# A change to a kernel

A Trainium2 kernel in raw Bass. Each change is traced through the code before it is run; then its result is given, and at the end why.

## The kernel

This version passes the check below.

~~~python
from contextlib import ExitStack
import concourse.bass as bass
from concourse import mybir
F32 = mybir.dt.float32
F32R = mybir.dt.float32r
ALU = mybir.AluOpType
ACT = mybir.ActivationFunctionType
AX = mybir.AxisListType
P = 128
PAIR = 2
EPS = 1e-5
RING = 4
WARM_UP = 8
def flamingo_block(nc, x, ctx_in, g_xattn, g_ffn, gate_w, up_w, down_w, fc1_w, fc2_w, expert_w,
                   ln_gamma, ln_beta, out):
    BATCH, TOK, HID = x.shape
    INNER = up_w.shape[1]
    LAT = fc1_w.shape[1]
    NE = gate_w.shape[1]
    KH = HID // P
    KI = INNER // P
    KL = LAT // P
    GROUPS = BATCH // PAIR
    GT = PAIR * TOK
    UPS = KI // PAIR
    HALF = HID // 2
    SCALE = float(TOK) ** -0.5
    assert TOK == P and HID == 512 and GT * PAIR == 512 and NE == 8
    assert KL * HID == KI // 2 * GT
    def nth(n, b):
        return PAIR * n + b + 1
    def is_first(g):
        return isinstance(g, int) and g == 0
    def is_second(g):
        return isinstance(g, int) and g == 1
    stack = ExitStack()
    with stack:
        def sb(name, shape, dt=F32):
            return stack.enter_context(nc.sbuf_tensor(name, shape, dt))
        def bank(name):
            return stack.enter_context(nc.psum_tensor(name, [P, 512], F32))
        def sem(name):
            return stack.enter_context(nc.semaphore(name))
        up_bank = [bank("up_bank0"), bank("up_bank1")]
        down_bank = [bank("down_bank0"), bank("down_bank1")]
        routed_banks = stack.enter_context(nc.psum_tensor("routed_banks", [P, 2, 512], F32))
        ctx_bank = bank("ctx_bank")
        tok_bank = bank("tok_bank")
        xs = sb("xs", [P, BATCH, HID])
        ctx = sb("ctx", [P, PAIR, HID])
        v_hi = sb("v_hi", [P, PAIR, HID], F32R)
        v_lo = sb("v_lo", [P, PAIR, HID], F32R)
        ctxT_hi = sb("ctxT_hi", [P, PAIR, KH, TOK], F32R)
        ctxT_lo = sb("ctxT_lo", [P, PAIR, KH, TOK], F32R)
        qT_hi = sb("qT_hi", [P, PAIR, KH, TOK], F32R)
        qT_lo = sb("qT_lo", [P, PAIR, KH, TOK], F32R)
        normed = sb("normed", [P, PAIR, HID])
        hT_hi = sb("hT_hi", [P, KH, GT], F32R)
        hT_lo = sb("hT_lo", [P, KH, GT], F32R)
        act2 = sb("act2", [P, 2, PAIR, GT])
        act2_hi = sb("act2_hi", [P, KI, GT], F32R)
        act2_lo = sb("act2_lo", [P, KI, GT], F32R)
        fc1T_hi, latW_hi = (act2_hi[:, at * KI // 2:(at + 1) * KI // 2, :].rearrange("p (l a) t -> p l (a t)", l=KL)
                            for at in range(2))
        fc1T_lo, latW_lo = (act2_lo[:, at * KI // 2:(at + 1) * KI // 2, :].rearrange("p (l a) t -> p l (a t)", l=KL)
                            for at in range(2))
        y = sb("y", [P, PAIR, HID])
        probs = sb("probs", [P, PAIR, TOK])
        probs_hi = sb("probs_hi", [P, PAIR, TOK], F32R)
        probs_lo = sb("probs_lo", [P, PAIR, TOK], F32R)
        raw = sb("raw", [P, RING, 1024])
        raw_expert = sb("raw_expert", [P, KL * LAT])
        up_hi = sb("up_hi", [P, UPS, KH, PAIR * P], F32R)
        up_lo = sb("up_lo", [P, UPS, KH, PAIR * P], F32R)
        down_hi = sb("down_hi", [P, KI, HID], F32R)
        down_lo = sb("down_lo", [P, KI, HID], F32R)
        W_hi = sb("W_hi", [P, KH, 2, HALF + NE], F32R)
        W_lo = sb("W_lo", [P, KH, 2, HALF + NE], F32R)
        expert_hi = sb("expert_hi", [P, KL, LAT], F32R)
        expert_lo = sb("expert_lo", [P, KL, LAT], F32R)
        fc2_hi = sb("fc2_hi", [P, KL, HID], F32R)
        fc2_lo = sb("fc2_lo", [P, KL, HID], F32R)
        gate = sb("gate", [P, KH, NE])
        gamma = sb("gamma", [P, HID])
        beta = sb("beta", [P, HID])
        gates = sb("gates", [P, 2])
        ident = sb("ident", [P, P])
        neg_half = sb("neg_half", [P, 1])
        LNS = ("x", "x1", "y")
        stats = {k: sb(f"stats_{k}", [P, PAIR, 6]) for k in LNS}
        moments = {k: sb(f"moments_{k}", [P, PAIR, 2]) for k in LNS}
        rstd = {k: sb(f"rstd_{k}", [P, PAIR, 1]) for k in LNS}
        neg_max = sb("neg_max", [P, PAIR, 1])
        exp_sum = sb("exp_sum", [P, PAIR, 1])
        exp_inv = sb("exp_inv", [P, PAIR, 1])
        row_max = sb("row_max", [P, PAIR, 1])
        top8 = sb("top8", [P, PAIR, 8])
        route = sb("route", [P, PAIR])
        x_loaded = [sem(f"x_loaded{b}") for b in range(PAIR)]
        ctx_loaded = [sem(f"ctx_loaded{b}") for b in range(PAIR)]
        gates_loaded = sem("gates_loaded")
        gate_loaded = sem("gate_loaded")
        affine_loaded = sem("affine_loaded")
        PIECES = ["fc1", "fc2", "up0", "up1", "up2", "up3"] + [f"down{j}" for j in range(UPS)]
        raw_loaded = {k: sem(f"{k}_loaded") for k in PIECES + ["expert"]}
        out_stored = sem("out_stored")
        waits_passed = sem("waits_passed")
        ident_zeroed = sem("ident_zeroed")
        ident_ready = sem("ident_ready")
        half_ready = sem("half_ready")
        tanh_ready = sem("tanh_ready")
        affine_ready = sem("affine_ready")
        hi_ready = {k: sem(f"{k}_hi_ready") for k in PIECES[1:] + ["expert"]}
        lo_ready = {k: sem(f"{k}_lo_ready") for k in PIECES[1:] + ["expert"]}
        gate_hi_ready = sem("gate_hi_ready")
        gate_lo_ready = sem("gate_lo_ready")
        fc1T_made = sem("fc1T_made")
        fc1T_hi_ready = sem("fc1T_hi_ready")
        fc1T_lo_ready = sem("fc1T_lo_ready")
        latW_made = sem("latW_made")
        latW_hi_ready = sem("latW_hi_ready")
        latW_lo_ready = sem("latW_lo_ready")
        W_made = sem("W_made")
        W_hi_ready = sem("W_hi_ready")
        W_lo_ready = sem("W_lo_ready")
        stats_ready = {k: sem(f"stats_{k}_ready") for k in LNS}
        moments_ready = {k: sem(f"moments_{k}_ready") for k in LNS}
        var_ready = {k: sem(f"var_{k}_ready") for k in LNS}
        rstd_ready = {k: sem(f"rstd_{k}_ready") for k in LNS}
        q_ready = sem("q_ready")
        v_hi_ready = sem("v_hi_ready")
        v_lo_ready = sem("v_lo_ready")
        ctxT_made = sem("ctxT_made")
        ctxT_hi_ready = sem("ctxT_hi_ready")
        ctxT_lo_ready = sem("ctxT_lo_ready")
        qT_made = sem("qT_made")
        qT_hi_ready = sem("qT_hi_ready")
        qT_lo_ready = sem("qT_lo_ready")
        scores_made = sem("scores_made")
        row_max_ready = sem("row_max_ready")
        neg_max_ready = sem("neg_max_ready")
        exp_ready = sem("exp_ready")
        exp_inv_ready = sem("exp_inv_ready")
        probs_ready = sem("probs_ready")
        probs_hi_ready = sem("probs_hi_ready")
        probs_lo_ready = sem("probs_lo_ready")
        attended = sem("attended")
        x1_ready = sem("x1_ready")
        h_ready = sem("h_ready")
        hT_made = sem("hT_made")
        hT_hi_ready = sem("hT_hi_ready")
        hT_lo_ready = sem("hT_lo_ready")
        up_made = sem("up_made")
        relu_ready = sem("relu_ready")
        square_ready = sem("square_ready")
        act2_hi_ready = sem("act2_hi_ready")
        act2_lo_ready = sem("act2_lo_ready")
        top_ready = sem("top_ready")
        route_ready = sem("route_ready")
        routed_made = sem("routed_made")
        scaled_ready = sem("scaled_ready")
        down_made = sem("down_made")
        y_ready = sem("y_ready")
        x1_beta_ready = sem("x1_beta_ready")
        y_gamma_ready = sem("y_gamma_ready")
        out_ready = sem("out_ready")
        def flat(t, *at):
            v = t[(slice(None),) + at]
            return v.rearrange("p a b -> p (a b)") if len(v.shape) == 3 else v
        def slot(k, size):
            return raw[:, PIECES.index(k) % RING, 0:size]
        piece = {
            "fc1": (fc1_w.rearrange("(k p) l -> p k l", p=P), slot("fc1", KH * LAT), None, None),
            "expert": (expert_w.rearrange("(k p) l -> p k l", p=P), raw_expert[:],
                       flat(expert_hi), flat(expert_lo)),
            "fc2": (fc2_w.rearrange("(k p) n -> p k n", p=P), slot("fc2", KL * HID), flat(fc2_hi), flat(fc2_lo)),
        }
        for j in range(UPS):
            piece[f"up{j}"] = (up_w.rearrange("(k p) i -> p k i", p=P)[:, :, j * PAIR * P:(j + 1) * PAIR * P],
                               slot(f"up{j}", KH * PAIR * P), flat(up_hi, j), flat(up_lo, j))
            piece[f"down{j}"] = (down_w.rearrange("(k p) n -> p k n", p=P)[:, PAIR * j:PAIR * (j + 1), :],
                                 slot(f"down{j}", PAIR * HID), flat(down_hi, slice(PAIR * j, PAIR * (j + 1))),
                                 flat(down_lo, slice(PAIR * j, PAIR * (j + 1))))
        def f32(ap):
            return ap.bitcast(F32)
        def turned_ctx_bank(n, b):
            if is_second(n):
                return down_bank[b]
            return up_bank[0] if is_first(n) and b else ctx_bank
        def turned_q_bank(n, b):
            return up_bank[1] if is_first(n) and b else tok_bank
        def turned_h_bank(n, b):
            return ctx_bank if is_first(n) and b else tok_bank
        W_bank = [routed_banks[:, 0, :], routed_banks[:, 1, :], down_bank[0][:], down_bank[1][:]]
        def W_halves(t, c):
            return t[:, c, :, 0:HALF]
        def halves(ap):
            return ap.rearrange("p (a n) -> p a n", a=2)
        def tokens(b):
            return slice(b * TOK, (b + 1) * TOK)
        def wait_apart(engine, on, value):
            engine.wait_ge(on, value)
            engine.sem_inc(waits_passed, 1)
        block = stack.enter_context(nc.Block())
        @block.sync
        def _(sp):
            def load_x(n, b):
                if not is_first(n):
                    sp.wait_ge(stats_ready["x"], nth(n, b) - PAIR)
                sp.dma_start(xs[:, PAIR * n + b, :], x[PAIR * n + b]).then_inc(x_loaded[b], 16)
            def load_ctx(n, b):
                if not is_first(n):
                    sp.wait_ge(v_hi_ready, nth(n, b) - PAIR)
                    sp.wait_ge(v_lo_ready, nth(n, b) - PAIR)
                    sp.wait_ge(ctxT_made, nth(n, b) - PAIR)
                sp.dma_start(ctx[:, b, :], ctx_in[PAIR * n + b]).then_inc(ctx_loaded[b], 16)
            def load_piece(k):
                at = 0 if k == "expert" else PIECES.index(k)
                if at >= RING:
                    before = PIECES[at - RING]
                    if before == "fc1":
                        sp.wait_ge(fc1T_made, KL)
                    else:
                        sp.wait_ge(hi_ready[before], 1)
                        sp.wait_ge(lo_ready[before], 1)
                src, dst, _, _ = piece[k]
                sp.dma_start(dst.rearrange("p (k n) -> p k n", k=src.shape[1]), src).then_inc(raw_loaded[k], 16)
            def store(g, b):
                sp.wait_ge(out_ready, nth(g, b))
                sp.dma_start(out[PAIR * g + b], xs[:, PAIR * g + b, :]).then_inc(out_stored, 16)
            load_x(0, 0)
            load_ctx(0, 0)
            load_x(0, 1)
            load_ctx(0, 1)
            load_piece("fc1")
            for g_at, g_in in enumerate((g_xattn, g_ffn)):
                sp.dma_start(gates[:, g_at:g_at + 1], g_in.rearrange("(a d) -> a d", a=1).to_broadcast([P, 1])
                             ).then_inc(gates_loaded, 16)
            load_piece("expert")
            load_piece("fc2")
            load_piece("up0")
            for b in range(PAIR):
                load_ctx(1, b)
            load_piece("up1")
            for b in range(PAIR):
                load_x(1, b)
            sp.dma_start(gate[:], gate_w.rearrange("(k p) e -> p k e", p=P)).then_inc(gate_loaded, 16)
            load_piece("up2")
            for t, src in ((gamma, ln_gamma), (beta, ln_beta)):
                sp.dma_start(t[:], src.rearrange("(a d) -> a d", a=1).to_broadcast([P, HID])
                             ).then_inc(affine_loaded, 16)
            for k in PIECES[5:]:
                load_piece(k)
            with sp.Fori(0, GROUPS - 2) as g:
                for b in range(PAIR):
                    sp.wait_ge(stats_ready["x"], PAIR * g + b + 1 + PAIR)
                    sp.dma_start(xs[:, PAIR * g + 2 * PAIR + b, :], x[PAIR * g + 2 * PAIR + b]
                                 ).then_inc(x_loaded[b], 16)
                    load_ctx(g + 2, b)
                for b in range(PAIR):
                    store(g, b)
            for g in range(GROUPS - 2, GROUPS):
                for b in range(PAIR):
                    store(g, b)
            sp.wait_ge(out_stored, 16 * BATCH)
        @block.tensor
        def _(pe):
            def product(to, parts, first, last):
                mm = None
                for at, (a_hi, a_lo, b_hi, b_lo) in enumerate(parts):
                    begins, ends = first and at == 0, last and at == len(parts) - 1
                    pe.matmul(to, a_hi, b_hi, start=begins, stop=False)
                    pe.matmul(to, a_hi, b_lo, start=False, stop=False)
                    mm = pe.matmul(to, a_lo, b_hi, start=False, stop=ends)
                return mm
            def transposed(to, src, made):
                for k in range(KH):
                    mm = pe.transpose(to[:, k * P:(k + 1) * P], src[:, k * P:(k + 1) * P], ident[:])
                mm.then_inc(made, 1)
            def keep_warm(free_bank, count):
                for _ in range(count):
                    pe.matmul(free_bank[:, 0:P], ident[:], ident[:], start=True, stop=True)
            def transpose_ctx(n, b):
                pe.wait_ge(ctx_loaded[b], 16 * (n + 1))
                if is_second(n):
                    pe.wait_ge(exp_ready, nth(n, b) - PAIR)
                elif not is_first(n):
                    pe.wait_ge(ctxT_lo_ready if b else x1_ready, nth(n, b) - 1)
                transposed(turned_ctx_bank(n, b), ctx[:, b, :], ctxT_made)
            def transpose_q(n, b):
                pe.wait_ge(q_ready, nth(n, b))
                if not is_first(n):
                    pe.wait_ge(qT_lo_ready if b else hT_lo_ready, nth(n, b) - 1)
                transposed(turned_q_bank(n, b), normed[:, b, :], qT_made)
            def scores(n, b):
                pe.wait_ge(qT_lo_ready, nth(n, b))
                pe.wait_ge(ctxT_lo_ready, nth(n, b))
                if not isinstance(n, int) or n > 1:
                    pe.wait_ge(y_ready, nth(n, b) - 2 * PAIR)
                elif n == 1:
                    pe.wait_ge(W_lo_ready, 3 + b)
                product(down_bank[b][:, 0:TOK],
                        [(qT_hi[:, b, k, :], qT_lo[:, b, k, :], ctxT_hi[:, b, k, :], ctxT_lo[:, b, k, :])
                         for k in range(KH)], True, True).then_inc(scores_made, 1)
            def attend(n, b):
                pe.wait_ge(probs_lo_ready, nth(n, b))
                pe.wait_ge(v_lo_ready, nth(n, b))
                pe.wait_ge(v_hi_ready, nth(n, b))
                if b:
                    pe.wait_ge(x1_ready, nth(n, b) - 1)
                elif is_second(n):
                    pe.wait_ge(hT_lo_ready, PAIR)
                else:
                    pe.wait_ge(ctxT_lo_ready, nth(n, b) + 1)
                product(ctx_bank[:], [(probs_hi[:, b, :], probs_lo[:, b, :], v_hi[:, b, :], v_lo[:, b, :])],
                        True, True).then_inc(attended, 1)
            def transpose_h(n, b):
                pe.wait_ge(h_ready, nth(n, b))
                if b and is_first(n):
                    pe.wait_ge(x1_ready, nth(n, b))
                elif b:
                    pe.wait_ge(hT_lo_ready, nth(n, b) - 1)
                else:
                    pe.wait_ge(qT_lo_ready, nth(n, b) + 1)
                transposed(turned_h_bank(n, b), normed[:, b, :], hT_made)
            def transpose_fc1(c):
                pe.wait_ge(raw_loaded["fc1"], 16)
                for k in range(KH):
                    mm = pe.transpose(routed_banks[:, c, k * P:(k + 1) * P],
                                      raw[:, 0, k * LAT + c * P:k * LAT + (c + 1) * P], ident[:])
                mm.then_inc(fc1T_made, 1)
            def fc1_expert(c):
                pe.wait_ge(fc1T_lo_ready, KL)
                pe.wait_ge(qT_lo_ready if c else ctxT_lo_ready, PAIR)
                pe.wait_ge(hi_ready["expert"], 1)
                pe.wait_ge(lo_ready["expert"], 1)
                product(up_bank[c][:],
                        [(expert_hi[:, k, c * P:(c + 1) * P], expert_lo[:, k, c * P:(c + 1) * P],
                          fc1T_hi[:, k, :], fc1T_lo[:, k, :]) for k in range(KL)], True, True
                        ).then_inc(latW_made, 1)
            def make_W(c):
                pe.wait_ge(latW_lo_ready, KL)
                pe.wait_ge(hi_ready["fc2"], 1)
                pe.wait_ge(lo_ready["fc2"], 1)
                if c >= 2:
                    pe.wait_ge(ctxT_lo_ready, nth(1, c - 2))
                product(W_bank[c],
                        [(latW_hi[:, k, c * P:(c + 1) * P], latW_lo[:, k, c * P:(c + 1) * P],
                          fc2_hi[:, k, :], fc2_lo[:, k, :]) for k in range(KL)], True, True
                        ).then_inc(W_made, 1)
            def up(g, j):
                if j == 0:
                    pe.wait_ge(hT_lo_ready, nth(g, PAIR - 1))
                if not is_first(g) or j >= 2:
                    pe.wait_ge(relu_ready, UPS * g + j + 1 - 2)
                elif j == 0:
                    pe.wait_ge(latW_lo_ready, KL)
                pe.wait_ge(hi_ready[f"up{j}"], 1)
                pe.wait_ge(lo_ready[f"up{j}"], 1)
                for c in range(PAIR):
                    mm = product(up_bank[j % 2][:, c * GT:(c + 1) * GT],
                                 [(up_hi[:, j, k, c * P:(c + 1) * P], up_lo[:, j, k, c * P:(c + 1) * P],
                                   hT_hi[:, k, :], hT_lo[:, k, :]) for k in range(KH)], True, True)
                mm.then_inc(up_made, 1)
            def routed(g, b):
                if b == 0:
                    pe.wait_ge(W_lo_ready, KH)
                    pe.wait_ge(gate_lo_ready, 1)
                if b or not is_first(g):
                    pe.wait_ge(scaled_ready, nth(g, b) - 1)
                for a, size in enumerate((HALF + NE, HALF)):
                    mm = product(routed_banks[:, a, 0:size],
                                 [(hT_hi[:, k, tokens(b)], hT_lo[:, k, tokens(b)],
                                   W_hi[:, k, a, 0:size], W_lo[:, k, a, 0:size]) for k in range(KH)], True, True)
                mm.then_inc(routed_made, 1)
            def down(g, b, half, scores_read=None):
                if half == 0:
                    pe.wait_ge(exp_ready, scores_read)
                for j in range(half * UPS // 2, (half + 1) * UPS // 2):
                    pe.wait_ge(act2_lo_ready, UPS * g + j + 1)
                    pe.wait_ge(hi_ready[f"down{j}"], 1)
                    pe.wait_ge(lo_ready[f"down{j}"], 1)
                    mm = product(down_bank[b][:],
                                 [(act2_hi[:, i, tokens(b)], act2_lo[:, i, tokens(b)],
                                   down_hi[:, i, :], down_lo[:, i, :]) for i in range(PAIR * j, PAIR * (j + 1))],
                                 j == 0, j == UPS - 1)
                if half == 1:
                    mm.then_inc(down_made, 1)
            def both(g):
                n = g + 1
                up(g, 0)
                if not is_first(g):
                    transpose_ctx(n, 0)
                up(g, 1)
                if not is_first(g):
                    transpose_ctx(n, 1)
                up(g, 2)
                up(g, 3)
                transpose_q(n, 0)
                routed(g, 0)
                transpose_q(n, 1)
                scores(n, 0)
                routed(g, 1)
                scores(n, 1)
                attend(n, 0)
                down(g, 0, 0, nth(n, 0))
                attend(n, 1)
                down(g, 0, 1)
                transpose_h(n, 0)
                down(g, 1, 0, nth(n, 1))
                transpose_h(n, 1)
                down(g, 1, 1)
            pe.wait_ge(ident_ready, 1)
            keep_warm(up_bank[0], WARM_UP)
            transpose_ctx(0, 0)
            transpose_q(0, 0)
            transpose_ctx(0, 1)
            transpose_fc1(0)
            transpose_q(0, 1)
            scores(0, 0)
            transpose_fc1(1)
            scores(0, 1)
            pe.wait_ge(qT_lo_ready, PAIR)
            keep_warm(tok_bank, 2)
            attend(0, 0)
            fc1_expert(0)
            attend(0, 1)
            fc1_expert(1)
            transpose_ctx(1, 0)
            transpose_ctx(1, 1)
            transpose_h(0, 0)
            make_W(0)
            make_W(1)
            transpose_h(0, 1)
            make_W(2)
            make_W(3)
            both(0)
            with pe.Fori(1, GROUPS - 1) as g:
                both(g)
            g = GROUPS - 1
            for j in range(UPS):
                up(g, j)
            for b in range(PAIR):
                routed(g, b)
                pe.wait_ge(y_ready, nth(g, b) - PAIR)
                down(g, b, 0, BATCH)
                down(g, b, 1)
        @block.scalar
        def _(act):
            def copied(to, src, ready):
                act.activation(to, src, ACT.Identity).then_inc(ready, 1)
            def split_hi(k):
                act.wait_ge(raw_loaded[k], 16)
                copied(piece[k][2], piece[k][1], hi_ready[k])
            def ctxT_hi_part(n, b):
                act.wait_ge(ctxT_made, nth(n, b))
                if not is_first(n):
                    act.wait_ge(scores_made, nth(n, b) - PAIR)
                copied(flat(ctxT_hi, b), turned_ctx_bank(n, b)[:], ctxT_hi_ready)
            def qT_hi_part(n, b):
                act.wait_ge(qT_made, nth(n, b))
                if not is_first(n):
                    act.wait_ge(scores_made, nth(n, b) - PAIR)
                copied(flat(qT_hi, b), turned_q_bank(n, b)[:], qT_hi_ready)
            def v_hi_part(n, b):
                act.wait_ge(ctx_loaded[b], 16 * (n + 1))
                if not is_first(n):
                    act.wait_ge(attended, nth(n, b) - PAIR)
                copied(v_hi[:, b, :], ctx[:, b, :], v_hi_ready)
            def exponentials(n, b):
                act.wait_ge(neg_max_ready, nth(n, b))
                if not is_first(n):
                    act.wait_ge(probs_lo_ready, nth(n, b) - PAIR)
                act.activation(probs[:, b, :], down_bank[b][:, 0:TOK], ACT.Exp, bias=neg_max[:, b, :], scale=SCALE,
                               accum_out=exp_sum[:, b, :]).then_inc(exp_ready, 1)
            def hT_hi_part(n, b):
                act.wait_ge(hT_made, nth(n, b))
                if not is_first(n):
                    act.wait_ge(routed_made, nth(n, b) - PAIR)
                copied(hT_hi[:, :, tokens(b)], turned_h_bank(n, b)[:].rearrange("p (k t) -> p k t", k=KH),
                       hT_hi_ready)
            def relu_squared(g, j):
                at = act2[:, j % 2, :, :].rearrange("p a t -> p (a t)")
                act.wait_ge(up_made, UPS * g + j + 1)
                if not is_first(g) or j >= 2:
                    act.wait_ge(act2_lo_ready, UPS * g + j + 1 - 2)
                act.activation(at, up_bank[j % 2][:], ACT.Relu).then_inc(relu_ready, 1)
                act.wait_ge(relu_ready, UPS * g + j + 1)
                if j == 0 and not is_first(g):
                    act.wait_ge(down_made, PAIR * g)
                act.activation(flat(act2_hi, slice(PAIR * j, PAIR * (j + 1))), at, ACT.Square
                               ).then_inc(act2_hi_ready, 1)
                act.wait_ge(act2_hi_ready, UPS * g + j + 1)
                act.activation(at, at, ACT.Square).then_inc(square_ready, 1)
            def scaled(g, b):
                act.wait_ge(routed_made, nth(g, b))
                act.wait_ge(route_ready, nth(g, b))
                if not is_first(g):
                    act.wait_ge(out_ready, nth(g, b) - PAIR)
                act.activation(halves(y[:, b, :]), routed_banks[:, :, 0:HALF], ACT.Identity, scale=route[:, b:b + 1]
                               ).then_inc(scaled_ready, 1)
            def fc1T_hi_part(c):
                act.wait_ge(fc1T_made, c + 1)
                copied(fc1T_hi[:, c, :], routed_banks[:, c, :], fc1T_hi_ready)
            def latW_hi_part(c):
                act.wait_ge(latW_made, c + 1)
                copied(latW_hi[:, c, :], up_bank[c][:], latW_hi_ready)
            def both(g):
                n = g + 1
                relu_squared(g, 0)
                if not is_first(g):
                    ctxT_hi_part(n, 0)
                    v_hi_part(n, 0)
                if is_first(g):
                    split_hi("up3")
                relu_squared(g, 1)
                if not is_first(g):
                    ctxT_hi_part(n, 1)
                    v_hi_part(n, 1)
                relu_squared(g, 2)
                if is_first(g):
                    split_hi("down0")
                relu_squared(g, 3)
                qT_hi_part(n, 0)
                if is_first(g):
                    split_hi("down1")
                    split_hi("down2")
                scaled(g, 0)
                qT_hi_part(n, 1)
                if is_first(g):
                    split_hi("down3")
                exponentials(n, 0)
                scaled(g, 1)
                exponentials(n, 1)
                hT_hi_part(n, 0)
                hT_hi_part(n, 1)
            ctxT_hi_part(0, 0)
            v_hi_part(0, 0)
            qT_hi_part(0, 0)
            ctxT_hi_part(0, 1)
            v_hi_part(0, 1)
            qT_hi_part(0, 1)
            fc1T_hi_part(0)
            act.wait_ge(gates_loaded, 32)
            act.activation(gates[:], gates[:], ACT.Tanh).then_inc(tanh_ready, 1)
            split_hi("expert")
            exponentials(0, 0)
            fc1T_hi_part(1)
            split_hi("fc2")
            exponentials(0, 1)
            split_hi("up0")
            latW_hi_part(0)
            split_hi("up1")
            latW_hi_part(1)
            hT_hi_part(0, 0)
            ctxT_hi_part(1, 0)
            ctxT_hi_part(1, 1)
            split_hi("up2")
            hT_hi_part(0, 1)
            v_hi_part(1, 0)
            v_hi_part(1, 1)
            for c in range(KH):
                act.wait_ge(W_made, c + 1)
                copied(W_halves(W_hi, c), halves(W_bank[c]), W_hi_ready)
            act.wait_ge(affine_loaded, 32)
            act.wait_ge(tanh_ready, 1)
            for t in (gamma, beta):
                act.activation(t[:], t[:], ACT.Identity, scale=gates[:, 1:2]).then_inc(affine_ready, 1)
            both(0)
            with act.Fori(1, GROUPS - 1) as g:
                both(g)
            g = GROUPS - 1
            for j in range(UPS):
                relu_squared(g, j)
            for b in range(PAIR):
                scaled(g, b)
        @block.vector
        def _(dve):
            def rest(to, whole, hi, ready):
                dve.tensor_tensor(to, whole, f32(hi), ALU.subtract).then_inc(ready, 1)
            def split_lo(k):
                dve.wait_ge(hi_ready[k], 1)
                rest(piece[k][3], piece[k][1], piece[k][2], lo_ready[k])
            def layernorm_stats(k, src, g, b):
                dve.bn_stats(stats[k][:, b, :], src).then_inc(stats_ready[k], 1)
                wait_apart(dve, stats_ready[k], nth(g, b))
                dve.bn_aggr(moments[k][:, b, :], stats[k][:, b, :]).then_inc(moments_ready[k], 1)
                dve.wait_ge(moments_ready[k], nth(g, b))
                dve.tensor_scalar(rstd[k][:, b, :], moments[k][:, b, 1:2], EPS, None, ALU.add
                                  ).then_inc(var_ready[k], 1)
            def q_stats(n, b):
                wait_apart(dve, x_loaded[b], 16 * (n + 1))
                layernorm_stats("x", xs[:, PAIR * n + b, :], n, b)
            def make_q(n, b):
                dve.wait_ge(rstd_ready["x"], nth(n, b))
                if not is_first(n):
                    dve.wait_ge(hT_made, nth(n, b) - PAIR)
                dve.tensor_scalar(normed[:, b, :], xs[:, PAIR * n + b, :], moments["x"][:, b, 0:1],
                                  rstd["x"][:, b, :], ALU.subtract, ALU.mult).then_inc(q_ready, 1)
            def ctxT_lo_part(n, b):
                dve.wait_ge(ctxT_hi_ready, nth(n, b))
                rest(flat(ctxT_lo, b), turned_ctx_bank(n, b)[:], flat(ctxT_hi, b), ctxT_lo_ready)
            def qT_lo_part(n, b):
                dve.wait_ge(qT_hi_ready, nth(n, b))
                rest(flat(qT_lo, b), turned_q_bank(n, b)[:], flat(qT_hi, b), qT_lo_ready)
            def score_max(n, b):
                dve.wait_ge(scores_made, nth(n, b))
                dve.tensor_reduce(row_max[:, b, :], down_bank[b][:, 0:TOK], AX.X, ALU.max).then_inc(row_max_ready, 1)
                dve.wait_ge(row_max_ready, nth(n, b))
                dve.tensor_scalar(neg_max[:, b, :], row_max[:, b, :], -SCALE, None, ALU.mult
                                  ).then_inc(neg_max_ready, 1)
            def make_probs(n, b):
                dve.wait_ge(exp_ready, nth(n, b))
                dve.reciprocal(exp_inv[:, b, :], exp_sum[:, b, :]).then_inc(exp_inv_ready, 1)
                dve.wait_ge(exp_inv_ready, nth(n, b))
                if is_first(n):
                    dve.wait_ge(tanh_ready, 1)
                dve.tensor_scalar(probs[:, b, :], probs[:, b, :], exp_inv[:, b, :], gates[:, 0:1],
                                  ALU.mult, ALU.mult).then_inc(probs_ready, 1)
                dve.wait_ge(probs_ready, nth(n, b))
                if not is_first(n):
                    dve.wait_ge(attended, nth(n, b) - PAIR)
                dve.tensor_copy(probs_hi[:, b, :], probs[:, b, :]).then_inc(probs_hi_ready, 1)
                dve.wait_ge(probs_hi_ready, nth(n, b))
                rest(probs_lo[:, b, :], probs[:, b, :], probs_hi[:, b, :], probs_lo_ready)
            def add_attended(n, b):
                at = xs[:, PAIR * n + b, :]
                dve.wait_ge(attended, nth(n, b))
                dve.tensor_tensor(at, at, ctx_bank[:], ALU.add).then_inc(x1_ready, 1)
            def x1_stats(n, b):
                wait_apart(dve, x1_ready, nth(n, b))
                layernorm_stats("x1", xs[:, PAIR * n + b, :], n, b)
            def make_x1(n, b):
                add_attended(n, b)
                x1_stats(n, b)
            def make_h(n, b):
                dve.wait_ge(rstd_ready["x1"], nth(n, b))
                dve.wait_ge(qT_made, nth(n, b))
                dve.tensor_scalar(normed[:, b, :], xs[:, PAIR * n + b, :], moments["x1"][:, b, 0:1],
                                  rstd["x1"][:, b, :], ALU.subtract, ALU.mult).then_inc(h_ready, 1)
            def hT_lo_part(n, b):
                dve.wait_ge(hT_hi_ready, nth(n, b))
                rest(hT_lo[:, :, tokens(b)], turned_h_bank(n, b)[:].rearrange("p (k t) -> p k t", k=KH),
                     hT_hi[:, :, tokens(b)], hT_lo_ready)
            def square_lo_part(g, j):
                src = act2[:, j % 2, :, :].rearrange("p a t -> p (a t)")
                hi = flat(act2_hi, slice(PAIR * j, PAIR * (j + 1)))
                lo = flat(act2_lo, slice(PAIR * j, PAIR * (j + 1)))
                dve.wait_ge(square_ready, UPS * g + j + 1)
                if j == 0 and not is_first(g):
                    dve.wait_ge(down_made, PAIR * g)
                rest(lo, src, hi, act2_lo_ready)
            def router_weight(g, b):
                wait_apart(dve, routed_made, nth(g, b))
                dve.max(top8[:, b, :], routed_banks[:, 0, HALF:HALF + NE]).then_inc(top_ready, 1)
                dve.wait_ge(top_ready, nth(g, b))
                if not is_first(g):
                    dve.wait_ge(scaled_ready, nth(g, b) - PAIR)
                dve.tensor_reduce(route[:, b:b + 1], top8[:, b, 0:2], AX.X, ALU.add).then_inc(route_ready, 1)
            def make_y(g, b):
                dve.wait_ge(down_made, nth(g, b))
                dve.wait_ge(scaled_ready, nth(g, b))
                dve.tensor_tensor(y[:, b, :], y[:, b, :], down_bank[b][:], ALU.add).then_inc(y_ready, 1)
                dve.wait_ge(y_ready, nth(g, b))
                layernorm_stats("y", y[:, b, :], g, b)
            def make_out(g, b):
                at = xs[:, PAIR * g + b, :]
                if is_first(g) and b == 0:
                    dve.wait_ge(affine_ready, 2)
                dve.scalar_tensor_tensor(out=y[:, b, :], in0=y[:, b, :], scalar=moments["y"][:, b, 0:1],
                                         in1=gamma[:], op0=ALU.subtract, op1=ALU.mult).then_inc(y_gamma_ready, 1)
                dve.wait_ge(y_gamma_ready, nth(g, b))
                dve.wait_ge(x1_beta_ready, nth(g, b))
                dve.wait_ge(rstd_ready["y"], nth(g, b))
                dve.scalar_tensor_tensor(out=at, in0=y[:, b, :], scalar=rstd["y"][:, b, :], in1=at,
                                         op0=ALU.mult, op1=ALU.add).then_inc(out_ready, 1)
            def fc1T_lo_part(c):
                dve.wait_ge(fc1T_hi_ready, c + 1)
                rest(fc1T_lo[:, c, :], routed_banks[:, c, :], fc1T_hi[:, c, :], fc1T_lo_ready)
            def latW_lo_part(c):
                dve.wait_ge(latW_hi_ready, c + 1)
                rest(latW_lo[:, c, :], up_bank[c][:], latW_hi[:, c, :], latW_lo_ready)
            def both(g):
                n = g + 1
                if not is_first(g):
                    q_stats(n, 0)
                    ctxT_lo_part(n, 0)
                square_lo_part(g, 0)
                make_q(n, 0)
                if is_first(g):
                    split_lo("up3")
                else:
                    q_stats(n, 1)
                    ctxT_lo_part(n, 1)
                square_lo_part(g, 1)
                make_q(n, 1)
                square_lo_part(g, 2)
                square_lo_part(g, 3)
                qT_lo_part(n, 0)
                if is_first(g):
                    split_lo("down1")
                router_weight(g, 0)
                qT_lo_part(n, 1)
                if is_first(g):
                    split_lo("down3")
                score_max(n, 0)
                make_probs(n, 0)
                router_weight(g, 1)
                score_max(n, 1)
                make_probs(n, 1)
                make_x1(n, 0)
                make_h(n, 0)
                make_x1(n, 1)
                make_h(n, 1)
                hT_lo_part(n, 0)
                make_y(g, 0)
                hT_lo_part(n, 1)
                make_out(g, 0)
                make_y(g, 1)
                make_out(g, 1)
            q_stats(0, 0)
            make_q(0, 0)
            q_stats(0, 1)
            ctxT_lo_part(0, 0)
            make_q(0, 1)
            qT_lo_part(0, 0)
            ctxT_lo_part(0, 1)
            qT_lo_part(0, 1)
            score_max(0, 0)
            fc1T_lo_part(0)
            make_probs(0, 0)
            score_max(0, 1)
            fc1T_lo_part(1)
            make_probs(0, 1)
            make_x1(0, 0)
            latW_lo_part(0)
            make_h(0, 0)
            add_attended(0, 1)
            latW_lo_part(1)
            x1_stats(0, 1)
            hT_lo_part(0, 0)
            make_h(0, 1)
            ctxT_lo_part(1, 0)
            ctxT_lo_part(1, 1)
            hT_lo_part(0, 1)
            q_stats(1, 0)
            q_stats(1, 1)
            for c in range(KH):
                dve.wait_ge(W_hi_ready, c + 1)
                rest(W_halves(W_lo, c), halves(W_bank[c]), W_halves(W_hi, c), W_lo_ready)
            dve.wait_ge(gate_loaded, 16)
            dve.tensor_copy(W_hi[:, :, 0, HALF:HALF + NE], gate[:]).then_inc(gate_hi_ready, 1)
            dve.wait_ge(gate_hi_ready, 1)
            rest(W_lo[:, :, 0, HALF:HALF + NE], gate[:], W_hi[:, :, 0, HALF:HALF + NE], gate_lo_ready)
            both(0)
            with dve.Fori(1, GROUPS - 1) as g:
                both(g)
            g = GROUPS - 1
            for j in range(UPS):
                square_lo_part(g, j)
            for b in range(PAIR):
                router_weight(g, b)
            for b in range(PAIR):
                make_y(g, b)
                make_out(g, b)
        @block.gpsimd
        def _(pool):
            def split_lo(k):
                pool.wait_ge(hi_ready[k], 1)
                pool.tensor_tensor(piece[k][3], piece[k][1], f32(piece[k][2]), ALU.subtract
                                   ).then_inc(lo_ready[k], 1)
            def inverse_root(k, g, b):
                pool.wait_ge(var_ready[k], nth(g, b))
                pool.tensor_tensor(rstd[k][:, b, :], rstd[k][:, b, :], neg_half[:], ALU.pow
                                   ).then_inc(rstd_ready[k], 1)
            def v_lo_part(n, b):
                pool.wait_ge(v_hi_ready, nth(n, b))
                pool.tensor_tensor(v_lo[:, b, :], ctx[:, b, :], f32(v_hi[:, b, :]), ALU.subtract
                                   ).then_inc(v_lo_ready, 1)
            def add_beta(n, b):
                pool.wait_ge(h_ready, nth(n, b))
                if is_first(n) and b == 0:
                    pool.wait_ge(affine_ready, 2)
                at = xs[:, PAIR * n + b, :]
                pool.tensor_tensor(at, at, beta[:], ALU.add).then_inc(x1_beta_ready, 1)
            def both(g):
                n = g + 1
                inverse_root("x", n, 0)
                v_lo_part(n, 0)
                inverse_root("x", n, 1)
                v_lo_part(n, 1)
                if is_first(g):
                    split_lo("down0")
                    split_lo("down2")
                inverse_root("x1", n, 0)
                inverse_root("x1", n, 1)
                add_beta(n, 0)
                inverse_root("y", g, 0)
                add_beta(n, 1)
                inverse_root("y", g, 1)
            pool.memset(neg_half[:], -0.5).then_inc(half_ready, 1)
            pool.memset(ident[:], 0.0).then_inc(ident_zeroed, 1)
            pool.wait_ge(ident_zeroed, 1)
            pool.affine_select(out=ident[:], in_=ident[:], compare_op=ALU.not_equal, fill=1.0, base=0,
                               pattern=[[-1, P]], channel_multiplier=1).then_inc(ident_ready, 1)
            pool.wait_ge(half_ready, 1)
            inverse_root("x", 0, 0)
            inverse_root("x", 0, 1)
            v_lo_part(0, 0)
            v_lo_part(0, 1)
            split_lo("expert")
            split_lo("fc2")
            inverse_root("x1", 0, 0)
            split_lo("up0")
            inverse_root("x1", 0, 1)
            split_lo("up1")
            split_lo("up2")
            add_beta(0, 0)
            add_beta(0, 1)
            both(0)
            with pool.Fori(1, GROUPS - 1) as g:
                both(g)
            g = GROUPS - 1
            for b in range(PAIR):
                inverse_root("y", g, b)
_INS = ["x", "ctx_4096", "g_xattn", "g_ffn", "L0_ffn_gate_w", "L0_ffn_up_w", "L0_ffn_down_w", "L0_ffn_fc1_w",
        "L0_ffn_fc2_w", "L0_ffn_expert_w", "L0_ffn_ln_gamma", "L0_ffn_ln_beta"]
def kernel(**inputs):
    import numpy as _np
    import concourse.bacc as _bacc
    from concourse import mybir as _mybir
    from concourse.bass_utils import run_bass_kernel_spmd as _run
    nc = _bacc.Bacc("TRN2", target_bir_lowering=False, num_devices=1)
    arrays, args = {}, []
    for name in _INS:
        a = _np.ascontiguousarray(inputs[name])
        arrays[f"in_{name}_dram"] = a
        args.append(nc.dram_tensor(f"in_{name}_dram", a.shape, _mybir.dt.from_np(a.dtype), kind="ExternalInput").ap())
    shape = inputs["x"].shape
    args.append(nc.dram_tensor("out_dram", shape, _mybir.dt.float32, kind="ExternalOutput").ap())
    flamingo_block(nc, *args)
    r = _run(nc, [arrays], core_ids=[0])
    return r.results[0]["out_dram"]
~~~

## The check

Each version is built for the chip and then run in the instruction-level simulator with its race detector on. The run must end, and the outputs must be finite and agree with the reference within bounds. A version can fail by a data race, a semaphore race, a deadlock, NaN or inf, wrong values, a read of memory that it has not written, or a refusal by the build. The simulator fills memory that was never written with NaN and refuses most reads of bytes that still belong to an earlier tile.

## Change 1, to the kernel above

~~~diff
--- before.py
+++ after.py
@@ -9,7 +9,7 @@
 P = 128
 PAIR = 2
 EPS = 1e-5
-RING = 4
+RING = 6
 WARM_UP = 8
 def flamingo_block(nc, x, ctx_in, g_xattn, g_ffn, gate_w, up_w, down_w, fc1_w, fc2_w, expert_w,
                    ln_gamma, ln_beta, out):
@@ -108,6 +108,7 @@
         ident_zeroed = sem("ident_zeroed")
         ident_ready = sem("ident_ready")
         half_ready = sem("half_ready")
+        warm_ready = sem("warm_ready")
         tanh_ready = sem("tanh_ready")
         affine_ready = sem("affine_ready")
         hi_ready = {k: sem(f"{k}_hi_ready") for k in PIECES[1:] + ["expert"]}
@@ -279,7 +280,7 @@
                 mm.then_inc(made, 1)
             def keep_warm(free_bank, count):
                 for _ in range(count):
-                    pe.matmul(free_bank[:, 0:P], ident[:], ident[:], start=True, stop=True)
+                    pe.matmul(free_bank[:, 0:P], normed[:, 0, 0:P], normed[:, 0, 0:P], start=True, stop=True)
             def transpose_ctx(n, b):
                 pe.wait_ge(ctx_loaded[b], 16 * (n + 1))
                 if is_second(n):
@@ -410,8 +411,9 @@
                 down(g, 1, 0, nth(n, 1))
                 transpose_h(n, 1)
                 down(g, 1, 1)
+            pe.wait_ge(warm_ready, 1)
+            keep_warm(up_bank[0], WARM_UP)
             pe.wait_ge(ident_ready, 1)
-            keep_warm(up_bank[0], WARM_UP)
             transpose_ctx(0, 0)
             transpose_q(0, 0)
             transpose_ctx(0, 1)
@@ -479,12 +481,14 @@
                     act.wait_ge(routed_made, nth(n, b) - PAIR)
                 copied(hT_hi[:, :, tokens(b)], turned_h_bank(n, b)[:].rearrange("p (k t) -> p k t", k=KH),
                        hT_hi_ready)
-            def relu_squared(g, j):
+            def relu(g, j):
                 at = act2[:, j % 2, :, :].rearrange("p a t -> p (a t)")
                 act.wait_ge(up_made, UPS * g + j + 1)
                 if not is_first(g) or j >= 2:
                     act.wait_ge(act2_lo_ready, UPS * g + j + 1 - 2)
                 act.activation(at, up_bank[j % 2][:], ACT.Relu).then_inc(relu_ready, 1)
+            def square(g, j):
+                at = act2[:, j % 2, :, :].rearrange("p a t -> p (a t)")
                 act.wait_ge(relu_ready, UPS * g + j + 1)
                 if j == 0 and not is_first(g):
                     act.wait_ge(down_made, PAIR * g)
@@ -507,39 +511,42 @@
                 copied(latW_hi[:, c, :], up_bank[c][:], latW_hi_ready)
             def both(g):
                 n = g + 1
-                relu_squared(g, 0)
+                relu(g, 0)
                 if not is_first(g):
                     ctxT_hi_part(n, 0)
+                square(g, 0)
+                if is_first(g):
+                    split_hi("down1")
+                else:
                     v_hi_part(n, 0)
-                if is_first(g):
-                    split_hi("up3")
-                relu_squared(g, 1)
+                relu(g, 1)
                 if not is_first(g):
                     ctxT_hi_part(n, 1)
+                square(g, 1)
+                if is_first(g):
+                    split_hi("down2")
+                else:
                     v_hi_part(n, 1)
-                relu_squared(g, 2)
+                relu(g, 2)
+                square(g, 2)
                 if is_first(g):
-                    split_hi("down0")
-                relu_squared(g, 3)
+                    split_hi("down3")
+                relu(g, 3)
                 qT_hi_part(n, 0)
-                if is_first(g):
-                    split_hi("down1")
-                    split_hi("down2")
+                square(g, 3)
                 scaled(g, 0)
                 qT_hi_part(n, 1)
-                if is_first(g):
-                    split_hi("down3")
                 exponentials(n, 0)
                 scaled(g, 1)
                 exponentials(n, 1)
                 hT_hi_part(n, 0)
                 hT_hi_part(n, 1)
             ctxT_hi_part(0, 0)
-            v_hi_part(0, 0)
             qT_hi_part(0, 0)
             ctxT_hi_part(0, 1)
+            v_hi_part(0, 0)
+            qT_hi_part(0, 1)
             v_hi_part(0, 1)
-            qT_hi_part(0, 1)
             fc1T_hi_part(0)
             act.wait_ge(gates_loaded, 32)
             act.activation(gates[:], gates[:], ACT.Tanh).then_inc(tanh_ready, 1)
@@ -558,10 +565,12 @@
             split_hi("up2")
             hT_hi_part(0, 1)
             v_hi_part(1, 0)
+            split_hi("up3")
             v_hi_part(1, 1)
             for c in range(KH):
                 act.wait_ge(W_made, c + 1)
                 copied(W_halves(W_hi, c), halves(W_bank[c]), W_hi_ready)
+            split_hi("down0")
             act.wait_ge(affine_loaded, 32)
             act.wait_ge(tanh_ready, 1)
             for t in (gamma, beta):
@@ -571,16 +580,14 @@
                 both(g)
             g = GROUPS - 1
             for j in range(UPS):
-                relu_squared(g, j)
+                relu(g, j)
+                square(g, j)
             for b in range(PAIR):
                 scaled(g, b)
         @block.vector
         def _(dve):
             def rest(to, whole, hi, ready):
                 dve.tensor_tensor(to, whole, f32(hi), ALU.subtract).then_inc(ready, 1)
-            def split_lo(k):
-                dve.wait_ge(hi_ready[k], 1)
-                rest(piece[k][3], piece[k][1], piece[k][2], lo_ready[k])
             def layernorm_stats(k, src, g, b):
                 dve.bn_stats(stats[k][:, b, :], src).then_inc(stats_ready[k], 1)
                 wait_apart(dve, stats_ready[k], nth(g, b))
@@ -687,22 +694,16 @@
                     ctxT_lo_part(n, 0)
                 square_lo_part(g, 0)
                 make_q(n, 0)
-                if is_first(g):
-                    split_lo("up3")
-                else:
+                if not is_first(g):
                     q_stats(n, 1)
                     ctxT_lo_part(n, 1)
                 square_lo_part(g, 1)
                 make_q(n, 1)
                 square_lo_part(g, 2)
+                qT_lo_part(n, 0)
                 square_lo_part(g, 3)
-                qT_lo_part(n, 0)
-                if is_first(g):
-                    split_lo("down1")
                 router_weight(g, 0)
                 qT_lo_part(n, 1)
-                if is_first(g):
-                    split_lo("down3")
                 score_max(n, 0)
                 make_probs(n, 0)
                 router_weight(g, 1)
@@ -718,6 +719,7 @@
                 make_out(g, 0)
                 make_y(g, 1)
                 make_out(g, 1)
+            dve.memset(normed[:, 0, 0:P], 0.0).then_inc(warm_ready, 1)
             q_stats(0, 0)
             make_q(0, 0)
             q_stats(0, 1)
@@ -785,13 +787,11 @@
                 pool.tensor_tensor(at, at, beta[:], ALU.add).then_inc(x1_beta_ready, 1)
             def both(g):
                 n = g + 1
-                inverse_root("x", n, 0)
-                v_lo_part(n, 0)
-                inverse_root("x", n, 1)
-                v_lo_part(n, 1)
-                if is_first(g):
-                    split_lo("down0")
-                    split_lo("down2")
+                if not is_first(g):
+                    inverse_root("x", n, 0)
+                    v_lo_part(n, 0)
+                    inverse_root("x", n, 1)
+                    v_lo_part(n, 1)
                 inverse_root("x1", n, 0)
                 inverse_root("x1", n, 1)
                 add_beta(n, 0)
@@ -815,6 +815,13 @@
             inverse_root("x1", 0, 1)
             split_lo("up1")
             split_lo("up2")
+            inverse_root("x", 1, 0)
+            inverse_root("x", 1, 1)
+            split_lo("up3")
+            for j in range(UPS):
+                split_lo(f"down{j}")
+            v_lo_part(1, 0)
+            v_lo_part(1, 1)
             add_beta(0, 0)
             add_beta(0, 1)
             both(0)
~~~

### Trace

1. The diff, hunk by hunk.
- `RING` goes 4 to 6: `raw` becomes [P, 6, 1024], and the slot and reload waits of the pieces shift.
- A new semaphore `warm_ready`.
- `keep_warm` reads `normed[:, 0, 0:P]` instead of `ident`. The first call now waits on `warm_ready` and stands before the `ident_ready` wait.
- ACT: `relu_squared` is split into `relu` and `square`. `ctxT_hi_part` and `qT_hi_part` go between them. The `split_hi` calls for up3 and down0..3 move. The prologue order of `v_hi_part` and `qT_hi_part` changes.
- DVE: `split_lo` is removed, `qT_lo_part(n, 0)` goes before `square_lo_part(g, 3)`, and a memset of `normed[:, 0, 0:P]` is added.
- Pool: x roots and `v_lo_part` of group 1 move out of `both(0)`. Pool takes up3 and all four down pieces.

2. Space. The asserts give HID 512, TOK 128, GT 256. Four up pieces give UPS = 4, KI = 8, so KL*512 = 4*256, KL = 2, LAT = 256.
- Bytes per partition: ctx 4096, v 8192, ctxT 8192, qT 8192, normed 4096, hT 8192, act2 4096, act2_hi/lo 16384, y 4096, the probs three 3072. Sum 68608.
- raw 6*4096 = 24576, raw_expert 2048, up 32768, down 32768, W 2*8448 = 16896, expert 4096, fc2 8192, gate 128, gamma and beta 4096, ident 512, small ones about 332. Sum 126412.
- Together about 195020, plus xs at 2048 per batch entry. BATCH is not printed. The loops `Fori(1, GROUPS - 1)` suggest GROUPS of at least 3. With BATCH 8 the total is about 211404. The Trainium skill's SBUF page gives about 208 KiB usable. That leaves about 1,400 bytes, which covers padding of the dozen tiny tensors. It fits at BATCH 8; a BATCH of 10 would not.

3. Ring of six. Slots: fc1 0, fc2 1, up0 2, up1 3, up2 4, up3 5, down0 0, down1 1, down2 2, down3 3. `before = PIECES[at - RING]` gives fc1 for down0, which waits `fc1T_made` at KL = 2, so both `transpose_fc1` calls have read slot 0. down1 waits fc2's hi and lo, down2 waits up0's, down3 waits up1's. `transpose_fc1` reads `raw[:, 0, ...]`, still slot 0. up2 and up3 have fresh slots, so no wait is needed.

4. Could the new Pool order block? After `split_lo("up2")`, `inverse_root("x", 1, 0)` waits `var_ready["x"]` at 3, made by DVE `q_stats(1, 0)` after `hT_lo_part(0, 1)`. That needs `make_h(0, 1)`, whose root is `inverse_root("x1", 0, 1)`, earlier on Pool. It also needs PE past `make_W(0)`, `make_W(1)`, which need fc2 lo (earlier on Pool) and `latW_lo_ready`. No cycle.
- `split_lo("up3")` needs ACT's split after `v_hi_part(1, 0)`. `split_lo("down0")` needs ACT after the W copies, which depend on PE `make_W(3)` and so on `ctxT_lo_ready` at 4, which DVE gives.
- `split_lo("down1")` needs ACT past `square(0, 0)`, which needs `up(0, 0)`: up0 lo is done.
- down2 follows `square(0, 1)`. down3 follows `square(0, 2)`, whose relu needs `act2_lo_ready` at 1 from DVE. DVE's `make_q(1, 0)` needs `rstd_ready["x"]` 3, which Pool has already given. `up(0, 3)` needs up3 lo, given before down0. This chain runs out to its end.

5. ACT against PE in `both`. For g = 1, PE issues up 0, transpose_ctx, up 1, transpose_ctx, up 2, up 3, transpose_q. ACT does relu 0, `ctxT_hi_part(2, 0)`, square 0 and so on. `square(1, 0)` waits `down_made` 2, from down of g = 0, earlier on PE. Moving `qT_hi_part(n, 0)` before `square(g, 3)`: transpose_q follows `up(g, 3)`, which waits `relu_ready` 4g+2, already passed. DVE takes `qT_lo_part` before `square_lo_part(g, 3)`, and neither it nor its producers need square 3. No block. `square` rereads the `act2` slot relu wrote, behind the `relu_ready` wait; nothing between them writes that slot.

6. Moved group 1 work: `v_lo_part(1, b)` now comes after the down splits, with `v_hi_ready` waited, and `attend(1, b)` waits `v_lo_ready`. SP's `load_ctx(2, b)` waits `v_lo_ready` too. Each `lo_ready` still has one incrementer, now Pool. Removed `dve` splits leave no other caller. Pool `tensor_tensor` operands are all SBUF, legal there.

7. The new memset and its reader. Writer: `dve.memset(normed[:, 0, 0:P], 0.0).then_inc(warm_ready, 1)`. Reader: `pe.wait_ge(warm_ready, 1)` then eight matmuls of `normed[:, 0, 0:P]`. The read is ordered after the write, so no NaN. The question is who overwrites those bytes next, and whether it waits for the eight reads.
- Next writer: DVE `make_q(0, 0)`, which writes `normed[:, 0, :]`, all 512 columns, 0:128 among them. Its waits: `rstd_ready["x"]` at 1; `hT_made` is skipped by `if not is_first(n)`.
- `rstd_ready["x"]` comes from Pool, which waited `var_ready["x"]` (DVE) and `half_ready` (Pool). DVE's stats waited `x_loaded[0]` and its own semaphores. `load_x(0, 0)` is SP's first DMA, without a wait.
- So nothing in the chain to `make_q(0, 0)` comes from PE. The warm-up matmuls increment nothing; the first PE increment is `ctxT_made` in `transpose_ctx(0, 0)`, which DVE reaches only in `ctxT_lo_part(0, 0)`, after `make_q(0, 0)` and `q_stats(0, 1)`.
- The PE reads and the DVE write of `normed[:, 0, 0:P]` are therefore unordered, a write after read. The architecture page of the Trainium skill says engines synchronise only through semaphores. In the old code the matmuls read `ident`, which nobody rewrites after `ident_ready`.

8. Is the gap harmless in time? Eight fp32 matmuls on a cold array take microseconds, and so does the x load plus statistics. The two are of the same order, and no line puts one ahead of the other.

9. The second call, `keep_warm(tok_bank, 2)`, after `qT_lo_ready` 2: it reads `normed[:, 0]`, holding q. PE saw `q_ready` in `transpose_q(0, 0)`. The next writer, `make_h(0, 0)`, needs `x1_ready`, hence `attended` 1, issued after these matmuls on PE, where the tensor-engine page states that matmuls complete in program order. It closes. `tok_bank` has been read by both q halves by then.

10. Weighing. Space is tight but holds at BATCH 8, and the reordered queues run without a cycle. The unordered pair in step 7 exists on every schedule as a missing order and is met at the very start: DVE `make_q(0, 0)` overwrites `normed` with no word from PE that the warm-up has read it. The forecast is a data race on `normed[:, 0, 0:P]`. The doubt left is whether the detector needs actual overlap.

Verdict before the run: it fails with a data race (chance of passing: 10 in 100).

### Result

The version failed with a data race.

~~~text
RaceCondition: Single-core race (core 0)
WRITE(normed) without proper synchronization with prior op READ(normed) which is PE instruction #8, but this WRITE is only synchronized with PE instructions through #0.
Prior Instruction I-201 :  PE Matmult out=[dt.float32@up_bank0_set:[[512, 128], [1, 128]]] in=[dt.float32@normed_set:[[1024, 128], [1, 128]], dt.float32@normed_set:[[1024, 128], [1, 128]]] start_tensor_calc=True stop_tensor_calc=True tile_size=(128, 128) tile_position=(0, 0) 
Current Instruction I-1537 : DVE TensorScalarPtr wait:S[rstd_x_ready]>=1 out=[dt.float32@normed_set:[[1024, 128], [1, 512]]] in=[dt.float32@xs_set:[[4096, 128], [1, 512]], dt.float32@moments_x_set:[[4, 128], [1, 1]], dt.float32@rstd_x_set:[[2, 128], [1, 1]]] op0=AluOpType.subtract reverse0=False op1=AluOpType.mult reverse1=False apply_transpose=False is_tensor_scalar_addr=False is_scalar_tensor_tensor=False is_tensor_tensor_scan=False negate_second_output=False  update:S[q_ready]++1
~~~

## Trying a fix

Step 7 of the trace found this fault. READ(normed), PE instruction #8, is the eighth of the WARM_UP matmuls into up_bank0; the DVE write is make_q(0, 0), updating q_ready after waiting only for rstd_x_ready, hence synchronized with PE through #0.

~~~diff
--- before.py
+++ after.py
@@ -281,5 +281,5 @@
             def keep_warm(free_bank, count):
                 for _ in range(count):
-                    pe.matmul(free_bank[:, 0:P], normed[:, 0, 0:P], normed[:, 0, 0:P], start=True, stop=True)
+                    pe.matmul(free_bank[:, 0:P], y[:, 0, 0:P], y[:, 0, 0:P], start=True, stop=True)
             def transpose_ctx(n, b):
                 pe.wait_ge(ctx_loaded[b], 16 * (n + 1))
@@ -720,5 +720,5 @@
                 make_y(g, 1)
                 make_out(g, 1)
-            dve.memset(normed[:, 0, 0:P], 0.0).then_inc(warm_ready, 1)
+            dve.memset(y[:, 0, 0:P], 0.0).then_inc(warm_ready, 1)
             q_stats(0, 0)
             make_q(0, 0)
~~~

The first write to y after the memset is scaled(0, 0), which waits routed_made at 1, issued on PE behind both keep_warm calls. make_q(0, 0) then overwrites nothing that the warm-up reads. No space, wait or semaphore count is added, so no cycle arises from the patch. The remaining risk is a second fault in the reordered splits, hidden because the run stopped early; the recounted waits show none. Chance of passing: 88 in 100.

The patched version passed the check.

The pass confirms the pair that step 7 found, and that no second fault lay behind it. The patched version was not run on a chip. It cures the fault and gives up no part of the change. A wait for `ctxT_made` at 1 in `make_q(0, 0)` would also do, at the cost of holding q behind the first context transposes. "is the eighth of the WARM_UP matmuls": `up_bank0` shows a warm-up matmul, but #8 counts PE instructions, so the eighth is only likely.

## Why change 1 failed

The rule comes from the architecture page of the Trainium skill: engines are ordered only by semaphores. A read that increments nothing is covered by a waited increment on a later matmul of the same engine, since the tensor-engine page states that matmuls complete in program order. Before the change the warm-up needed no such cover, because nothing rewrites `ident` after `ident_ready`.

On a chip the values would not suffer: the product lands in `up_bank[0]`, and `transpose_ctx(0, 1)` overwrites all 512 columns on the same engine before anyone reads it. Only the checker objects; not run on a chip.

The trace in hindsight. The forecast of the trace was right, and step 7 decided it.

Step 9 is loose in "`tok_bank` has been read by both q halves": it is true of the hi and lo parts of batch 0's q, and false if the halves are the two batches, because `turned_q_bank(0, 1)` returns `up_bank[1]`; the closure holds either way. Step 2 is false in "the dozen tiny tensors": 17 are declared, 332 bytes in all. Its padding remark is a guess.

Step 8's "take microseconds" for eight fp32 matmuls is also a guess.

The message settles two doubts: the `xs` stride of 4096 elements means BATCH 8, as step 2 supposed, and the detector asks for an ordering, not an overlap. Step 7 did not ask whether the values read matter; they do not. The pass of the patched version bears out steps 4 to 6, which found no block in the reordered queues.

To carry over. When filler matmuls are pointed at a borrowed buffer, find the buffer's next writer and check that its waits lead back to the last read itself or to a later instruction of the reading engine that completes after it, even if the product is thrown away.
